# A change to a kernel

A Trainium2 kernel in raw Bass. Each change is traced through the code before it is run; then its result is given, and at the end why.

## The inputs

The reference program's inputs, by name, type and shape:

~~~text
L0_attn_x: float32 [16, 512, 256]
L0_attn_norm_scale: float32 [256]
L0_attn_norm_bias: float32 [256]
L0_attn_W_in: float32 [256, 1024]
L0_attn_conv_w: float32 [512, 3]
L0_attn_conv_b: float32 [512]
L0_attn_W_dt: float32 [512, 512]
L0_attn_b_dt: float32 [512]
L0_attn_A_log: float32 [512, 16]
L0_attn_D_param: float32 [512]
L0_attn_W_B: float32 [512, 16]
L0_attn_W_C: float32 [512, 16]
L0_attn_W_out: float32 [512, 256]
L0_ffn_gate_weight: float32 [16, 256]
L0_ffn_e_bias: float32 [16]
L0_ffn_gate_proj: float32 [16, 128, 256]
L0_ffn_up_proj: float32 [16, 128, 256]
L0_ffn_down_proj: float32 [16, 256, 128]
L0_c: float32 [16, 256]
L0_wmod: float32 [256, 1536]
~~~

## The kernel

This version passes the check below. Parts that the changes do not touch are left out, as marked.

~~~python
from contextlib import ExitStack
import concourse.bass as bass
from concourse import mybir
F32 = mybir.dt.float32
BF16 = mybir.dt.bfloat16
ALU = mybir.AluOpType
ACT = mybir.ActivationFunctionType
AX = mybir.AxisListType
P = 128
ENGINES = ("tensor", "vector", "scalar", "gpsimd", "sync")
class Token:
    def __init__(self, engine, part, sem, step):
        self.engine, self.part, self.sem, self.step = engine, part, sem, step
        self.waited = False
        self.count = 0
class Program:
    def __init__(self, nc, sems, dma_sems):
        self.nc, self.sems, self.dma_sems = nc, sems, dma_sems
        self.parts = []
    def begin(self, loop=None):
        self.parts.append({"loop": loop, "queue": {e: [] for e in ENGINES}, "tokens": []})
    def op(self, engine, emit, after=()):
        part = self.parts[-1]
        tok = Token(engine, len(self.parts) - 1, self.sems[engine], 1)
        self._queue(part, engine, emit, after, tok)
        return tok
    def before(self, *names):
        return [Token(n, -1, self.sems.get(n) or self.dma_sems[n], 1) for n in names]
    def dma(self, engine, stream, emit, after=()):
        part = self.parts[-1]
        tok = Token(engine, len(self.parts) - 1, self.dma_sems[stream], 16)
        tok.waited = True
        self._queue(part, engine, emit, after, tok)
        return tok
    def _queue(self, part, engine, emit, after, tok):
        flat = []
        for t in after:
            flat += [t] if isinstance(t, Token) else list(t or ())
        after = flat
        part["queue"][engine].append((emit, after, tok))
        part["tokens"].append(tok)
        for t in after:
            t.waited = True
    def close(self):
        totals = {}
        for part in self.parts:
            last = {}
            for t in part["tokens"]:
                last[t.sem] = t
            for t in last.values():
                t.waited = True
            local = {}
            for t in part["tokens"]:
                if t.waited:
                    local[t.sem] = local.get(t.sem, 0) + t.step
                    t.count = local[t.sem]
            part["base"] = dict(totals)
            part["per_turn"] = local
            turns = 1 if part["loop"] is None else part["loop"][1] - part["loop"][0]
            for s, n in local.items():
                totals[s] = totals.get(s, 0) + n * turns
        self.totals = totals
    def replay(self, eng, engine):
        for index, part in enumerate(self.parts):
            if part["loop"] is None:
                self._run(eng, engine, index, part, None)
            elif part["queue"][engine]:
                with eng.Fori(*part["loop"]) as i:
                    self._run(eng, engine, index, part, i)
    def _run(self, eng, engine, index, part, i):
        seen = {}
        for emit, after, tok in part["queue"][engine]:
# ... lines 73 to 76 left out
            for sem, local in need.items():
# ... lines 78 to 85 left out
                elif value:
                    eng.wait_ge(sem, value)
            made = emit(eng, i)
            if tok.waited:
                made.then_inc(tok.sem, tok.step)
def interleave(*streams):
    done = [0] * len(streams)
    live = list(range(len(streams)))
    while live:
        k = min(live, key=lambda s: (done[s] + 1) / streams[s][1])
        try:
            next(streams[k][0])
            done[k] += 1
        except StopIteration:
            live.remove(k)
def build(nc, d, out):
    NB, T, H = d["L0_attn_x"].shape
    INNER = d["L0_attn_W_dt"].shape[0]
    NS = d["L0_attn_A_log"].shape[1]
    E, I, _ = d["L0_ffn_gate_proj"].shape
    NMOD = 6
    TT, HK, DK = T // P, H // P, INNER // P
    BC = 2 * NS
    SPLIT = 3
    NGRP, GRP = 4, E // 4
    EPS = 1e-5
    NEG = -3.0e38
    UNITS_HALF = NS
    RING, BC_RING = 6, 3
    FULL = P // 4
    assert BC == FULL and I == P and E <= FULL and DK == 4 and TT * H == 2 * T
    ctx = ExitStack()
    with ctx:
        def sb(name, shape, dt=F32):
            return ctx.enter_context(nc.sbuf_tensor(name, shape, dt))
# ... lines 121 to 124 left out
        gate_t = sb("gate_t", [P, E, HK, I])
        up_t = sb("up_t", [P, E, HK, I])
        down_t = sb("down_t", [I, E, H])
        router_t = sb("router_t", [P, HK, E])
        ident = sb("ident", [P, P])
        sel = sb("sel", [SPLIT * FULL, BC, P], BF16)
# ... lines 131 to 139 left out
        minus_half = sb("minus_half", [P, TT])
        xt = sb("xt", [P, TT, H])
        ht = sb("ht", [P, TT, H])
        z = sb("z", [P, TT, H])
        x1 = sb("x1", [P, TT, H])
        xn_t = sb("xn_t", [P, HK, T])
        h2_t = sb("h2_t", [P, HK, T])
        mod_row = sb("mod_row", [P, 4, H])
        gb_row = sb("gb_row", [P, H])
        mod_col = sb("mod_col", [P, 2 * HK])
        xb = sb("xb", [P, DK, T])
        gz = sb("gz", [P, DK, T])
        dt = sb("dt", [P, DK, T])
        dtx = sb("dtx", [P, DK, T])
        unit = sb("unit", [P, RING, 2, T])
        b_bc = sb("b_bc", [P, BC_RING, T])
        c_bc = sb("c_bc", [P, BC_RING, T])
        conv = sb("conv", [P, 2, T])
        tnh = sb("tnh", [P, 2, T])
        bc_stack = sb("bc_stack", [SPLIT * FULL, T], BF16)
        w_stack = sb("w_stack", [SPLIT * FULL, T], BF16)
        rest = sb("rest", [SPLIT * FULL, T])
        second = sb("second", [SPLIT * FULL, T], BF16)
        act = sb("act", [P, 2, T])
        etanh = sb("etanh", [P, T])
        st = sb("st", [P, TT, 6])
        mv = sb("mv", [P, TT, 2])
        ve = sb("ve", [P, TT])
        rstd = sb("rstd", [P, TT])
        st2 = sb("st2", [P, TT, 6])
# ... lines 170 to 191 left out
        r_den = sb("r_den", [P, TT])
        r_rec = sb("r_rec", [P, TT])
        w3 = sb("w3", [P, TT, SPLIT * FULL])
        flat = unit[:, :, :, :].rearrange("p r a t -> p (r a t)")
        wmod = flat[:, 0:2 * NMOD * H].rearrange("p (k n) -> p k n", k=2)
        stage = [flat[:, q * 4 * H:(q + 1) * 4 * H] for q in range(3, 6)]
        c_t = dtx[:, 0, 0:2 * NB].rearrange("p (k b) -> p k b", k=2)
        c_th = dtx[:, 0, 64:64 + 2 * NB].rearrange("p (k b) -> p k b", k=2)
        c_si = dtx[:, 0, 128:128 + 2 * NB].rearrange("p (k b) -> p k b", k=2)
        modr = dt[0:NB, :, :].rearrange("p a t -> p (a t)")
        gabs = gz[0:NB, 0, 0:H]
        gsgn = gz[0:NB, 1, 0:H]
        ybank = ctx.enter_context(nc.psum_tensor("ybank", [P, 2, T], F32))
        mbank = ctx.enter_context(nc.psum_tensor("mbank", [P, 2, T], F32))
        abank = [ctx.enter_context(nc.psum_tensor(f"abank{k}", [P, T], F32)) for k in range(2)]
        wbank = [ctx.enter_context(nc.psum_tensor(f"wbank{k}", [P, T], F32)) for k in range(2)]
        mod_dram = nc.dram_tensor("mod_scratch", (NB, NMOD * H), F32, kind="Internal").ap()
        sems = {e: ctx.enter_context(nc.semaphore(f"done_{e}")) for e in ENGINES}
        dma_sems = {s: ctx.enter_context(nc.semaphore(f"dma_{s}")) for s in
                    ("weights", "stage0", "stage1", "stage2", "x", "mods", "gb", "cols", "out")}
        pr = Program(nc, sems, dma_sems)
        def pe(emit, *after):
            return pr.op("tensor", emit, after)
        def ve_(emit, *after):
            return pr.op("vector", emit, after)
        def pause(*after):
            ve_(lambda e, i: e.memset(mark[:, :], 0.0), *after)
        def sc(emit, *after):
            return pr.op("scalar", emit, after)
        def po(emit, *after):
            return pr.op("gpsimd", emit, after)
        last = {}
        work = {"turn": 0, "free": [None, None]}
        def fill(matmuls, *after):
            k = work["turn"] % 2
            work["turn"] += 1
            work["k"] = k
            tok = None
            for n, m in enumerate(matmuls):
                waits = (*after, work["free"][k]) if n == 0 else ()
                tok = pe(lambda e, i, m=m, b=wbank[k]: m(e, i, b), *waits)
            return wbank[k], tok
        def freed(tok):
            work["free"][work["k"]] = tok
            return tok
        def setup():
            loads = []
            def load(dst, src):
                loads.append(pr.dma("sync", "weights", lambda e, i: e.dma_start(dst, src)))
            for k in range(2):
# ... lines 242 to 279 left out
            last["halved"] = ve_(lambda e, i: e.tensor_scalar(a_neg[:, :, :], a_neg[:, :, :], -1.0, None, ALU.mult), t)
# ... lines 281 to 311 left out
            for n, (src, dst, split) in enumerate(chunks):
# ... lines 313 to 334 left out
                free[n % 3] = m
        def norm_rows(src, dst, stats, after, free_dst):
            s_, m_, v_, r_ = stats
            toks = [ve_(lambda e, i, t=t: e.bn_stats(s_[:, t, :], src[:, t, :]), after) for t in range(TT)]
            pause(toks[-1])
            toks = [ve_(lambda e, i, t=t: e.bn_aggr(m_[:, t, :], s_[:, t, :])) for t in range(TT)]
            t1 = ve_(lambda e, i: e.tensor_scalar(v_[:, :], m_[:, :, 1], EPS, None, ALU.add), toks[-1])
            t2 = po(lambda e, i: e.tensor_tensor(r_[:, :], v_[:, :], minus_half[:, :], ALU.pow), t1, last["const"])
            yield
            for t in range(TT):
                tok = ve_(lambda e, i, t=t: e.tensor_scalar(dst[:, t, :], src[:, t, :], m_[:, t, 0:1], r_[:, t:t + 1],
                                                            ALU.subtract, ALU.mult), t2, free_dst)
            last["normed"] = tok
            yield
        def split3(bank, filled, stack, free_stack):
            a = sc(lambda e, i: e.activation(stack[:, :], bank[0:SPLIT * FULL, :], ACT.Copy), filled, free_stack)
            r = freed(ve_(lambda e, i: e.tensor_tensor(rest[:, :], bank[0:SPLIT * FULL, :], stack[:, :], ALU.subtract),
                          a, last.get("rest")))
            s2 = sc(lambda e, i: e.activation(second[:, :], rest[:, :], ACT.Copy), r)
            p1 = sc(lambda e, i: e.activation(stack[FULL:2 * FULL, :], second[FULL:2 * FULL, :], ACT.Copy), s2)
            r2 = po(lambda e, i: e.tensor_tensor(rest[2 * FULL:, :], rest[2 * FULL:, :], second[2 * FULL:, :],
                                                 ALU.subtract), s2)
            done = sc(lambda e, i: e.activation(stack[2 * FULL:, :], rest[2 * FULL:, :], ACT.Copy), r2, p1)
            last["rest"] = done
            return done
        def front():
            x_in, mods = d["L0_attn_x"], mod_dram
            row = lambda i: 0 if i is None else i
            def x_row(i):
                v = x_in.rearrange("b (t p) h -> p b t h", p=P)
                return v[:, bass.ds(row(i), 1), :, :].rearrange("p b t h -> p (b t) h")
            def mod_slice(i, a, b):
                return mods[bass.ds(row(i), 1), a:b]
# ... lines 368 to 374 left out
            t = po(lambda e, i: e.tensor_tensor(ht[:, :, :], ht[:, :, :], bcast(1), ALU.mult), last["normed"], md)
            t = po(lambda e, i: e.tensor_tensor(ht[:, :, :], ht[:, :, :], bcast(0), ALU.add), t)
            last["h"] = t
            yield
            yield from norm_rows(ht, z, (st, mv, ve, rstd), t, last.get("z_read"))
            normed = last["normed"]
            for k in range(HK):
                bank, m = fill([lambda e, i, b, t=t_, k=k: e.transpose(
                    b[:, t * P:(t + 1) * P], z[:, t, k * P:(k + 1) * P], ident[:, :]) for t_ in range(TT)],
                    normed, last["ident"])
                last["z_read"] = m
                xn = freed(sc(lambda e, i, k=k, bank=bank: e.activation(
                    xn_t[:, k, :], bank[:, :], ACT.Identity, bias=n_bias[:, k:k + 1], scale=n_scale[:, k:k + 1]),
                    m, last.get("xn_read")))
                yield
            for m_ in range(2 * DK):
                bank, m = fill([lambda e, i, b, k=k, m_=m_: e.matmul(
                    b[:, :], w_in[:, k, m_ * P:(m_ + 1) * P], xn_t[:, k, :], start=k == 0, stop=k == HK - 1)
                    for k in range(HK)], xn)
                last["xn_read"] = m
                if m_ < DK:
                    q, cv, th = m_, conv[:, m_ % 2, :], tnh[:, m_ % 2, :]
                    t0 = sc(lambda e, i, q=q, cv=cv, bank=bank: e.activation(
                        cv, bank[:, :], ACT.Identity, bias=conv_b[:, q:q + 1], scale=conv_w[:, q, 1:2]),
                        m, last.get(f"conv{q % 2}"), last["halved"])
                    t0 = ve_(lambda e, i, q=q, cv=cv, bank=bank: e.scalar_tensor_tensor(
                        out=cv[:, 1:T], in0=bank[:, 0:T - 1], scalar=conv_w[:, q, 0:1], in1=cv[:, 1:T],
                        op0=ALU.mult, op1=ALU.add), t0, last["halved"])
                    t0 = freed(ve_(lambda e, i, q=q, cv=cv, bank=bank: e.scalar_tensor_tensor(
                        out=cv[:, 0:T - 1], in0=bank[:, 1:T], scalar=conv_w[:, q, 2:3], in1=cv[:, 0:T - 1],
                        op0=ALU.mult, op1=ALU.add), t0))
                    t1 = sc(lambda e, i, cv=cv, th=th: e.activation(th, cv, ACT.Tanh), t0, last.get(f"tnh{q % 2}"))
                    t1 = ve_(lambda e, i, q=q, cv=cv, th=th: e.scalar_tensor_tensor(
                        out=xb[:, q, :], in0=th, scalar=1.0, in1=cv, op0=ALU.add, op1=ALU.mult), t1)
                    last[f"conv{q % 2}"] = last[f"tnh{q % 2}"] = last["xb"] = t1
                else:
                    q, th = m_ - DK, tnh[:, m_ % 2, :]
# ... lines 412 to 434 left out
            last["dt"] = t2
            last["dtx"] = po(lambda e, i: e.tensor_tensor(dtx[:, :, :], dt[:, :, :], xb[:, :, :], ALU.mult), t2, last["xb"])
            yield
        def scan():
            NU = 2 * UNITS_HALF
            u_done, b_done, c_done, scan_done, g_done, add_done, sum_done = {}, {}, {}, {}, {}, {}, {}
            def broadcast(k):
                n, s = k % NS, k % BC_RING
                for rowi, dst, made, free in ((n, b_bc, b_done, u_done.get(k - BC_RING)),
                                              (NS + n, c_bc, c_done, g_done.get(k - BC_RING))):
                    free = free or last.get("bring")
                    bank, m = fill([lambda e, i, b, rowi=rowi: e.matmul(
                        b[:, :], sel[:, rowi, :], bc_stack[:, :], start=True, stop=True)], last["bc"], last["sel"])
                    last["bc_read"] = m
                    made[k] = freed(sc(lambda e, i, dst=dst, s=s, bank=bank: e.activation(
                        dst[:, s, :], bank[:, :], ACT.Copy), m, free))
            def drive(k):
                q, r, s = k // NS, k % RING, k % BC_RING
                u_done[k] = po(lambda e, i: e.tensor_tensor(
                    unit[:, r, :, :], dtx[:, 2 * q:2 * q + 2, :], b_bc[:, s:s + 1, :].to_broadcast([P, 2, T]), ALU.mult),
                    b_done[k], last["dtx"], sum_done.get(k // 2 - RING // 2) or last.get("sums"))
            def recur(k):
                q, n, r = k // NS, k % NS, k % RING
                for a in range(2):
                    ex = sc(lambda e, i, a=a: e.activation(
                        abank[a][:, :], dt[:, 2 * q + a, :], ACT.Exp, scale=a_neg[:, 2 * q + a, n:n + 1]),
                        last["dt"], scan_done.get((k - 1, a)) or last.get("scans"))
                    scan_done[k, a] = ve_(lambda e, i, a=a: e.tensor_tensor_scan(
                        unit[:, r, a, :], abank[a][:, :], unit[:, r, a, :], 0.0, ALU.mult, ALU.add), ex, u_done[k])
                last["dtexp"] = ex
            def times_c(k):
                r, s = k % RING, k % BC_RING
                g_done[k] = ve_(lambda e, i: e.tensor_tensor(
                    unit[:, r, :, :], unit[:, r, :, :], c_bc[:, s:s + 1, :].to_broadcast([P, 2, T]), ALU.mult),
                    scan_done[k, 1], c_done[k])
            def add_pair(k):
                q, p = k // NS, k // 2
                r0, r1 = (k - 1) % RING, k % RING
                add_done[p] = po(lambda e, i: e.tensor_tensor(
                    unit[:, r0, :, :], unit[:, r0, :, :], unit[:, r1, :, :], ALU.add), g_done[k])
                first, final = k % NS == 1, k % NS == NS - 1
                for a in range(2):
                    sum_done[p] = pe(lambda e, i, a=a: e.matmul(
                        ybank[:, a, :], ident[:, :], unit[:, r0, a, :], start=first, stop=final),
                        add_done[p], last.get("y_read") if first else None)
            def finish(q):
                s = sum_done[(q + 1) * NS // 2 - 1]
                for a in range(2):
                    m = 2 * q + a
                    t0 = ve_(lambda e, i, a=a, m=m: e.scalar_tensor_tensor(
                        out=xb[:, m, :], in0=xb[:, m, :], scalar=d_par[:, m:m + 1], in1=ybank[:, a, :],
                        op0=ALU.mult, op1=ALU.add), s)
                    last["y_read"] = t0
                    last["y2"] = ve_(lambda e, i, m=m: e.tensor_tensor(
                        dt[:, m, :], xb[:, m, :], gz[:, m, :], ALU.mult), t0, last["dtexp"])
            broadcast(0)
            broadcast(1)
            drive(0)
            yield
            for k in range(NU):
                if k + 2 < NU:
                    broadcast(k + 2)
                if k + 1 < NU:
                    drive(k + 1)
                recur(k)
                if k >= 1:
                    times_c(k - 1)
                if k >= 2 and k % 2 == 0:
                    add_pair(k - 1)
                if k == NS + 1:
                    pass
                if k == NS:
                    finish(0)
                yield
            times_c(NU - 1)
            add_pair(NU - 1)
            finish(1)
            last["bring"] = g_done[NU - 1]
            last["scans"] = scan_done[NU - 1, 1]
            last["sums"] = sum_done[NU // 2 - 1]
            last["dtx_read"] = u_done[NU - 1]
            yield
        def project():
            out_t = None
            for t in range(TT):
                for k in range(DK):
                    out_t = pe(lambda e, i, t=t, k=k: e.matmul(
                        ybank[:, :, :].rearrange("p a n -> p (a n)")[:, t * H:(t + 1) * H],
                        dt[:, k, t * P:(t + 1) * P], w_out[:, k, :],
                        start=(k == 0 and t % 2 == 0), stop=(k == DK - 1), skip_group_check=True),
                        last["y2"], last["y_read"], last["halved"])
            last["y2_read"] = out_t
            yb = ybank[:, :, :].rearrange("p a (t h) -> p (a t) h", h=H)
            t0 = ve_(lambda e, i: e.tensor_tensor(ht[:, :, :], yb, ht[:, :, :], ALU.add), out_t, last["h"])
            last["y_read"] = t0
            t0 = po(lambda e, i: e.tensor_tensor(ht[:, :, :], ht[:, :, :],
                                                 mod_row[:, 2:3, :].to_broadcast([P, TT, H]), ALU.mult), t0)
            last["x1"] = po(lambda e, i: e.tensor_tensor(x1[:, :, :], xt[:, :, :], ht[:, :, :], ALU.add),
                            t0, last.get("moe_add"))
            yield
        def route(shift):
            row = lambda i: (NB - 1) if i is None else i - shift
            src = lambda i, a, b: mod_dram[bass.ds(row(i), 1), a:b]
            gb = pr.dma("sync", "gb", lambda e, i: e.dma_start(
# ... lines 539 to 608 left out
            last["w3_read"] = m
            last["w"] = split3(bank, m, w_stack, last.get("w_read"))
            yield
        def experts(shift):
            row = lambda i: (NB - 1) if i is None else i - shift
            mb = mbank[:, :, :].rearrange("p a n -> p (a n)")
            a_done = {}
            def down(e_, tiles):
                for t in tiles:
                    last["down"] = pe(lambda e, i, t=t: e.matmul(
                        mb[:, t * H:(t + 1) * H], act[:, e_ % 2, t * P:(t + 1) * P], down_t[:, e_, :],
                        start=(e_ == 0 and t % 2 == 0), stop=(e_ == E - 1), skip_group_check=True),
                        a_done[e_], last.get("moe_read"))
            down_done = {}
            for e_ in range(E):
                a = act[:, e_ % 2, :]
                bank, m = fill([lambda e, i, b, k=k: e.matmul(
                    b[:, :], gate_t[:, e_, k, :], h2_t[:, k, :], start=k == 0, stop=k == HK - 1)
                    for k in range(HK)], last["h2"])
                t0 = sc(lambda e, i, bank=bank: e.activation(etanh[:, :], bank[:, :], ACT.Tanh, scale=0.5),
                        m, last.get("etanh_read"))
                t1 = freed(ve_(lambda e, i, a=a, bank=bank: e.scalar_tensor_tensor(
                    out=a, in0=etanh[:, :], scalar=1.0, in1=bank[:, :], op0=ALU.add, op1=ALU.mult),
                    t0, down_done.get(e_ - 2) or last.get("down")))
                last["etanh_read"] = t1
                if e_:
                    down(e_ - 1, (0, 1))
                yield
                bank, m = fill([lambda e, i, b, k=k: e.matmul(
                    b[:, :], up_t[:, e_, k, :], h2_t[:, k, :], start=k == 0, stop=k == HK - 1)
                    for k in range(HK)])
                last["h2_read"] = m
                t1 = freed(ve_(lambda e, i, a=a, bank=bank: e.tensor_tensor(a, a, bank[:, :], ALU.mult), m, t1))
                if e_:
                    down(e_ - 1, (2, 3))
                    down_done[e_ - 1] = last["down"]
                yield
                bank, m = fill([lambda e, i, b: e.matmul(
                    b[:, :], sel[:, e_, :], w_stack[:, :], start=True, stop=True)], last["w"])
                last["w_read"] = m
                a_done[e_] = freed(ve_(lambda e, i, a=a, bank=bank: e.tensor_tensor(a, a, bank[:, :], ALU.mult), m, t1))
                yield
            down(E - 1, (0, 1, 2, 3))
            mo = mbank[:, :, :].rearrange("p a (t h) -> p (a t) h", h=H)
            t0 = ve_(lambda e, i: e.tensor_tensor(z2[:, :, :], mo, gb_row[:, :].rearrange(
                "p (a h) -> p a h", a=1).to_broadcast([P, TT, H]), ALU.mult), last["down"], last["gb"],
                last["z2_read"], last.get("out"))
            last["moe_read"] = last["gb_read"] = t0
            t0 = po(lambda e, i: e.tensor_tensor(z2[:, :, :], z2[:, :, :], x1[:, :, :], ALU.add), t0)
            last["moe_add"] = t0
            last["out"] = last["z2_read"] = pr.dma("sync", "out", lambda e, i: e.dma_start(
                out.rearrange("b (t p) h -> p b t h", p=P)[:, bass.ds(row(i), 1), :, :].rearrange(
                    "p b t h -> p (b t) h"), z2[:, :, :]), [t0])
            yield
        z2 = sb("z2", [P, TT, H])
        F, R, S, M = 21, 10, 34, 49
        pr.begin()
        setup()
        for g in (front, scan, project):
            for _ in g():
                pass
        if work["turn"] % 2:
            work["turn"] += 1
        pr.begin(loop=(1, NB))
        turn0 = work["turn"]
        work["free"] = [pr.before("scalar", "vector")] * 2
        for name in ("ident", "sel", "const", "mod", "halved"):
            last[name] = None
        for name, who in (("h2_read", "tensor"), ("w_read", "tensor"), ("down", "tensor"), ("w3_read", "tensor"),
                          ("moe_read", "vector"), ("gb_read", "vector"), ("etanh_read", "vector"),
                          ("h2", "scalar"), ("moe_add", "gpsimd"), ("z2_read", "out"), ("out", "out")):
            last[name] = pr.before(who)
        interleave((front(), F), (route(1), R))
        interleave((scan(), S), (experts(1), M))
        for _ in project():
            pass
        work["turn"] += (work["turn"] - turn0) % 2
        assert (work["turn"] - turn0) % 2 == 0, "the work banks take turns evenly in the loop"
        pr.begin()
        for g in (route(0), experts(0)):
            for _ in g:
                pass
        pr.close()
        ctx.enter_context(nc.allow_non_contiguous_dma(reason="small vectors onto partitions"))
        block = ctx.enter_context(nc.Block())
        @block.tensor
        def _(eng):
            pr.replay(eng, "tensor")
        @block.vector
        def _(eng):
            pr.replay(eng, "vector")
        @block.scalar
        def _(eng):
            pr.replay(eng, "scalar")
        @block.gpsimd
        def _(eng):
            pr.replay(eng, "gpsimd")
        @block.sync
        def _(eng):
            pr.replay(eng, "sync")
            eng.wait_ge(dma_sems["out"], pr.totals[dma_sems["out"]])
_INS = ['L0_attn_x', 'L0_attn_norm_scale', 'L0_attn_norm_bias', 'L0_attn_W_in', 'L0_attn_conv_w', 'L0_attn_conv_b',
        'L0_attn_W_dt', 'L0_attn_b_dt', 'L0_attn_A_log', 'L0_attn_D_param', 'L0_attn_W_B', 'L0_attn_W_C',
        'L0_attn_W_out', 'L0_ffn_gate_weight', 'L0_ffn_e_bias', 'L0_ffn_gate_proj', 'L0_ffn_up_proj',
        'L0_ffn_down_proj', 'L0_c', 'L0_wmod']
def kernel(**inputs):
# ... lines 715 to 720 left out
    for name in _INS:
        a = _np.ascontiguousarray(inputs[name])
        arrays[f"in_{name}_dram"] = a
        aps[name] = nc.dram_tensor(f"in_{name}_dram", a.shape, _mybir.dt.from_np(a.dtype), kind="ExternalInput").ap()
    shape = inputs["L0_attn_x"].shape
    out = nc.dram_tensor("out_0_dram", shape, _mybir.dt.float32, kind="ExternalOutput").ap()
# ... lines 727 to 730 left out
~~~

## The check

Each version is built for the chip and then run in the instruction-level simulator with its race detector on. The run must end, and the outputs must be finite and agree with the reference within bounds. A version can fail by a data race, a semaphore race, a deadlock, NaN or inf, wrong values, a read of memory that it has not written, or a refusal by the build. The simulator fills memory that was never written with NaN and refuses most reads of bytes that still belong to an earlier tile.

## Change 1, to the kernel above

~~~diff
--- before.py
+++ after.py
@@ -33,10 +33,7 @@
         self._queue(part, engine, emit, after, tok)
         return tok
     def _queue(self, part, engine, emit, after, tok):
-        flat = []
-        for t in after:
-            flat += [t] if isinstance(t, Token) else list(t or ())
-        after = flat
+        after = flat(after)
         part["queue"][engine].append((emit, after, tok))
         part["tokens"].append(tok)
         for t in after:
@@ -88,6 +85,10 @@
             made = emit(eng, i)
             if tok.waited:
                 made.then_inc(tok.sem, tok.step)
+def flat(tokens):
+    if isinstance(tokens, Token):
+        return [tokens]
+    return [t for x in tokens or () for t in flat(x)]
 def interleave(*streams):
     done = [0] * len(streams)
     live = list(range(len(streams)))
@@ -111,7 +112,8 @@
     EPS = 1e-5
     NEG = -3.0e38
     UNITS_HALF = NS
-    RING, BC_RING = 6, 3
+    RING, BC_RING, MOE_RING = 8, 4, 4
+    HT = T // 2
     FULL = P // 4
     assert BC == FULL and I == P and E <= FULL and DK == 4 and TT * H == 2 * T
     ctx = ExitStack()
@@ -140,9 +142,7 @@
         minus_half = sb("minus_half", [P, TT])
         xt = sb("xt", [P, TT, H])
         ht = sb("ht", [P, TT, H])
-        z = sb("z", [P, TT, H])
         x1 = sb("x1", [P, TT, H])
-        xn_t = sb("xn_t", [P, HK, T])
         h2_t = sb("h2_t", [P, HK, T])
         mod_row = sb("mod_row", [P, 4, H])
         gb_row = sb("gb_row", [P, H])
@@ -154,14 +154,15 @@
         unit = sb("unit", [P, RING, 2, T])
         b_bc = sb("b_bc", [P, BC_RING, T])
         c_bc = sb("c_bc", [P, BC_RING, T])
-        conv = sb("conv", [P, 2, T])
-        tnh = sb("tnh", [P, 2, T])
+        conv, tnh, xn_t = unit[:, 0, :, :], unit[:, 1, :, :], unit[:, 3, :, :]
+        z = unit[:, 2, :, :].rearrange("p a t -> p (a t)").rearrange("p (t h) -> p t h", h=H)
         bc_stack = sb("bc_stack", [SPLIT * FULL, T], BF16)
         w_stack = sb("w_stack", [SPLIT * FULL, T], BF16)
         rest = sb("rest", [SPLIT * FULL, T])
         second = sb("second", [SPLIT * FULL, T], BF16)
-        act = sb("act", [P, 2, T])
-        etanh = sb("etanh", [P, T])
+        act = sb("act", [P, MOE_RING, HT])
+        etanh = sb("etanh", [P, 2, HT])
+        w_all = sb("w_all", [P, 2, HT])
         st = sb("st", [P, TT, 6])
         mv = sb("mv", [P, TT, 2])
         ve = sb("ve", [P, TT])
@@ -192,9 +193,9 @@
         r_den = sb("r_den", [P, TT])
         r_rec = sb("r_rec", [P, TT])
         w3 = sb("w3", [P, TT, SPLIT * FULL])
-        flat = unit[:, :, :, :].rearrange("p r a t -> p (r a t)")
-        wmod = flat[:, 0:2 * NMOD * H].rearrange("p (k n) -> p k n", k=2)
-        stage = [flat[:, q * 4 * H:(q + 1) * 4 * H] for q in range(3, 6)]
+        ring = unit[:, :, :, :].rearrange("p r a t -> p (r a t)")
+        wmod = ring[:, 0:2 * NMOD * H].rearrange("p (k n) -> p k n", k=2)
+        stage = [ring[:, q * 4 * H:(q + 1) * 4 * H] for q in range(3, 6)]
         c_t = dtx[:, 0, 0:2 * NB].rearrange("p (k b) -> p k b", k=2)
         c_th = dtx[:, 0, 64:64 + 2 * NB].rearrange("p (k b) -> p k b", k=2)
         c_si = dtx[:, 0, 128:128 + 2 * NB].rearrange("p (k b) -> p k b", k=2)
@@ -202,9 +203,9 @@
         gabs = gz[0:NB, 0, 0:H]
         gsgn = gz[0:NB, 1, 0:H]
         ybank = ctx.enter_context(nc.psum_tensor("ybank", [P, 2, T], F32))
-        mbank = ctx.enter_context(nc.psum_tensor("mbank", [P, 2, T], F32))
+        mbank = ctx.enter_context(nc.psum_tensor("mbank", [P, T], F32))
         abank = [ctx.enter_context(nc.psum_tensor(f"abank{k}", [P, T], F32)) for k in range(2)]
-        wbank = [ctx.enter_context(nc.psum_tensor(f"wbank{k}", [P, T], F32)) for k in range(2)]
+        wbank = [ctx.enter_context(nc.psum_tensor(f"wbank{k}", [P, T], F32)) for k in range(3)]
         mod_dram = nc.dram_tensor("mod_scratch", (NB, NMOD * H), F32, kind="Internal").ap()
         sems = {e: ctx.enter_context(nc.semaphore(f"done_{e}")) for e in ENGINES}
         dma_sems = {s: ctx.enter_context(nc.semaphore(f"dma_{s}")) for s in
@@ -221,18 +222,20 @@
         def po(emit, *after):
             return pr.op("gpsimd", emit, after)
         last = {}
-        work = {"turn": 0, "free": [None, None]}
-        def fill(matmuls, *after):
-            k = work["turn"] % 2
-            work["turn"] += 1
+        rings = {"wide": (0, 1, 2), "experts": (0, 1), "rows": (2,)}
+        work = {"turn": 0, "free": [None] * 3, "k": 0}
+        def fill(matmuls, *after, ring="wide"):
+            banks = rings[ring]
+            k = banks[work["turn"] % len(banks)]
+            work["turn"] += len(banks) > 1
             work["k"] = k
             tok = None
             for n, m in enumerate(matmuls):
                 waits = (*after, work["free"][k]) if n == 0 else ()
                 tok = pe(lambda e, i, m=m, b=wbank[k]: m(e, i, b), *waits)
             return wbank[k], tok
-        def freed(tok):
-            work["free"][work["k"]] = tok
+        def freed(tok, k=None):
+            work["free"][work["k"] if k is None else k] = tok
             return tok
         def setup():
             loads = []
@@ -358,6 +361,7 @@
             last["rest"] = done
             return done
         def front():
+            work["turn"] = 0
             x_in, mods = d["L0_attn_x"], mod_dram
             row = lambda i: 0 if i is None else i
             def x_row(i):
@@ -376,7 +380,7 @@
             t = po(lambda e, i: e.tensor_tensor(ht[:, :, :], ht[:, :, :], bcast(0), ALU.add), t)
             last["h"] = t
             yield
-            yield from norm_rows(ht, z, (st, mv, ve, rstd), t, last.get("z_read"))
+            yield from norm_rows(ht, z, (st, mv, ve, rstd), t, (last.get("z_read"), last.get("sums")))
             normed = last["normed"]
             for k in range(HK):
                 bank, m = fill([lambda e, i, b, t=t_, k=k: e.transpose(
@@ -385,7 +389,7 @@
                 last["z_read"] = m
                 xn = freed(sc(lambda e, i, k=k, bank=bank: e.activation(
                     xn_t[:, k, :], bank[:, :], ACT.Identity, bias=n_bias[:, k:k + 1], scale=n_scale[:, k:k + 1]),
-                    m, last.get("xn_read")))
+                    m, last.get("xn_read"), last.get("sums")))
                 yield
             for m_ in range(2 * DK):
                 bank, m = fill([lambda e, i, b, k=k, m_=m_: e.matmul(
@@ -396,14 +400,14 @@
                     q, cv, th = m_, conv[:, m_ % 2, :], tnh[:, m_ % 2, :]
                     t0 = sc(lambda e, i, q=q, cv=cv, bank=bank: e.activation(
                         cv, bank[:, :], ACT.Identity, bias=conv_b[:, q:q + 1], scale=conv_w[:, q, 1:2]),
-                        m, last.get(f"conv{q % 2}"), last["halved"])
+                        m, last.get(f"conv{q % 2}"), last["halved"], last.get("sums"))
                     t0 = ve_(lambda e, i, q=q, cv=cv, bank=bank: e.scalar_tensor_tensor(
                         out=cv[:, 1:T], in0=bank[:, 0:T - 1], scalar=conv_w[:, q, 0:1], in1=cv[:, 1:T],
                         op0=ALU.mult, op1=ALU.add), t0, last["halved"])
                     t0 = freed(ve_(lambda e, i, q=q, cv=cv, bank=bank: e.scalar_tensor_tensor(
                         out=cv[:, 0:T - 1], in0=bank[:, 1:T], scalar=conv_w[:, q, 2:3], in1=cv[:, 0:T - 1],
                         op0=ALU.mult, op1=ALU.add), t0))
-                    t1 = sc(lambda e, i, cv=cv, th=th: e.activation(th, cv, ACT.Tanh), t0, last.get(f"tnh{q % 2}"))
+                    t1 = sc(lambda e, i, cv=cv, th=th: e.activation(th, cv, ACT.Tanh), t0, last.get(f"tnh{q % 2}"), last.get("sums"))
                     t1 = ve_(lambda e, i, q=q, cv=cv, th=th: e.scalar_tensor_tensor(
                         out=xb[:, q, :], in0=th, scalar=1.0, in1=cv, op0=ALU.add, op1=ALU.mult), t1)
                     last[f"conv{q % 2}"] = last[f"tnh{q % 2}"] = last["xb"] = t1
@@ -435,24 +439,30 @@
             last["dt"] = t2
             last["dtx"] = po(lambda e, i: e.tensor_tensor(dtx[:, :, :], dt[:, :, :], xb[:, :, :], ALU.mult), t2, last["xb"])
             yield
-        def scan():
+        def scan(experts=None):
             NU = 2 * UNITS_HALF
+            work["turn"] = 0
             u_done, b_done, c_done, scan_done, g_done, add_done, sum_done = {}, {}, {}, {}, {}, {}, {}
-            def broadcast(k):
+            def broadcast(k, part):
+                if k >= NU:
+                    return
                 n, s = k % NS, k % BC_RING
-                for rowi, dst, made, free in ((n, b_bc, b_done, u_done.get(k - BC_RING)),
-                                              (NS + n, c_bc, c_done, g_done.get(k - BC_RING))):
-                    free = free or last.get("bring")
-                    bank, m = fill([lambda e, i, b, rowi=rowi: e.matmul(
-                        b[:, :], sel[:, rowi, :], bc_stack[:, :], start=True, stop=True)], last["bc"], last["sel"])
-                    last["bc_read"] = m
-                    made[k] = freed(sc(lambda e, i, dst=dst, s=s, bank=bank: e.activation(
-                        dst[:, s, :], bank[:, :], ACT.Copy), m, free))
+                rowi, dst, made, free = ((n, b_bc, b_done, u_done.get(k - BC_RING)),
+                                         (NS + n, c_bc, c_done, g_done.get(k - BC_RING)))[part]
+                free = free or last.get("bring")
+                bank, m = fill([lambda e, i, b: e.matmul(
+                    b[:, :], sel[:, rowi, :], bc_stack[:, :], start=True, stop=True)], last["bc"], last["sel"],
+                    ring="rows")
+                last["bc_read"] = m
+                made[k] = freed(sc(lambda e, i: e.activation(dst[:, s, :], bank[:, :], ACT.Copy), m, free))
             def drive(k):
+                if k >= NU:
+                    return
                 q, r, s = k // NS, k % RING, k % BC_RING
                 u_done[k] = po(lambda e, i: e.tensor_tensor(
                     unit[:, r, :, :], dtx[:, 2 * q:2 * q + 2, :], b_bc[:, s:s + 1, :].to_broadcast([P, 2, T]), ALU.mult),
-                    b_done[k], last["dtx"], sum_done.get(k // 2 - RING // 2) or last.get("sums"))
+                    b_done[k], last["dtx"], sum_done.get(k // 2 - RING // 2) or last.get("sums"),
+                    last["tnh0"], last["tnh1"])
             def recur(k):
                 q, n, r = k // NS, k % NS, k % RING
                 for a in range(2):
@@ -463,20 +473,28 @@
                         unit[:, r, a, :], abank[a][:, :], unit[:, r, a, :], 0.0, ALU.mult, ALU.add), ex, u_done[k])
                 last["dtexp"] = ex
             def times_c(k):
+                if not 0 <= k < NU:
+                    return
                 r, s = k % RING, k % BC_RING
                 g_done[k] = ve_(lambda e, i: e.tensor_tensor(
                     unit[:, r, :, :], unit[:, r, :, :], c_bc[:, s:s + 1, :].to_broadcast([P, 2, T]), ALU.mult),
                     scan_done[k, 1], c_done[k])
             def add_pair(k):
-                q, p = k // NS, k // 2
                 r0, r1 = (k - 1) % RING, k % RING
-                add_done[p] = po(lambda e, i: e.tensor_tensor(
-                    unit[:, r0, :, :], unit[:, r0, :, :], unit[:, r1, :, :], ALU.add), g_done[k])
+                if k % 2 and 0 <= k < NU:
+                    add_done[k // 2] = po(lambda e, i: e.tensor_tensor(
+                        unit[:, r0, :, :], unit[:, r0, :, :], unit[:, r1, :, :], ALU.add), g_done[k])
+            def sum_pair(k):
+                if not (k % 2 and 0 <= k < NU):
+                    return
+                p, r0 = k // 2, (k - 1) % RING
                 first, final = k % NS == 1, k % NS == NS - 1
                 for a in range(2):
                     sum_done[p] = pe(lambda e, i, a=a: e.matmul(
                         ybank[:, a, :], ident[:, :], unit[:, r0, a, :], start=first, stop=final),
                         add_done[p], last.get("y_read") if first else None)
+                if final:
+                    finish(k // NS)
             def finish(q):
                 s = sum_done[(q + 1) * NS // 2 - 1]
                 for a in range(2):
@@ -487,33 +505,35 @@
                     last["y_read"] = t0
                     last["y2"] = ve_(lambda e, i, m=m: e.tensor_tensor(
                         dt[:, m, :], xb[:, m, :], gz[:, m, :], ALU.mult), t0, last["dtexp"])
-            broadcast(0)
-            broadcast(1)
+            for k in range(3):
+                broadcast(k, 0)
+                broadcast(k, 1)
             drive(0)
-            yield
-            for k in range(NU):
-                if k + 2 < NU:
-                    broadcast(k + 2)
-                if k + 1 < NU:
-                    drive(k + 1)
-                recur(k)
-                if k >= 1:
-                    times_c(k - 1)
-                if k >= 2 and k % 2 == 0:
-                    add_pair(k - 1)
-                if k == NS + 1:
-                    pass
-                if k == NS:
-                    finish(0)
-                yield
-            times_c(NU - 1)
-            add_pair(NU - 1)
-            finish(1)
+            drive(1)
+            if experts:
+                experts.weigh(0)
+            for k in range(NU + 4):
+                if k < NU:
+                    recur(k)
+                broadcast(k + 3, 0)
+                if experts:
+                    experts.scale(k - 1)
+                    experts.products(k)
+                broadcast(k + 3, 1)
+                if experts:
+                    experts.gate(k)
+                    experts.down(k - 1)
+                    experts.weigh(k + 1)
+                times_c(k - 1)
+                if experts:
+                    experts.combine(k)
+                add_pair(k - 2)
+                drive(k + 2)
+                sum_pair(k - 3)
             last["bring"] = g_done[NU - 1]
             last["scans"] = scan_done[NU - 1, 1]
             last["sums"] = sum_done[NU // 2 - 1]
             last["dtx_read"] = u_done[NU - 1]
-            yield
         def project():
             out_t = None
             for t in range(TT):
@@ -531,7 +551,6 @@
                                                  mod_row[:, 2:3, :].to_broadcast([P, TT, H]), ALU.mult), t0)
             last["x1"] = po(lambda e, i: e.tensor_tensor(x1[:, :, :], xt[:, :, :], ht[:, :, :], ALU.add),
                             t0, last.get("moe_add"))
-            yield
         def route(shift):
             row = lambda i: (NB - 1) if i is None else i - shift
             src = lambda i, a, b: mod_dram[bass.ds(row(i), 1), a:b]
@@ -609,85 +628,109 @@
             last["w3_read"] = m
             last["w"] = split3(bank, m, w_stack, last.get("w_read"))
             yield
-        def experts(shift):
-            row = lambda i: (NB - 1) if i is None else i - shift
-            mb = mbank[:, :, :].rearrange("p a n -> p (a n)")
-            a_done = {}
-            def down(e_, tiles):
-                for t in tiles:
-                    last["down"] = pe(lambda e, i, t=t: e.matmul(
-                        mb[:, t * H:(t + 1) * H], act[:, e_ % 2, t * P:(t + 1) * P], down_t[:, e_, :],
-                        start=(e_ == 0 and t % 2 == 0), stop=(e_ == E - 1), skip_group_check=True),
-                        a_done[e_], last.get("moe_read"))
-            down_done = {}
-            for e_ in range(E):
-                a = act[:, e_ % 2, :]
-                bank, m = fill([lambda e, i, b, k=k: e.matmul(
-                    b[:, :], gate_t[:, e_, k, :], h2_t[:, k, :], start=k == 0, stop=k == HK - 1)
-                    for k in range(HK)], last["h2"])
-                t0 = sc(lambda e, i, bank=bank: e.activation(etanh[:, :], bank[:, :], ACT.Tanh, scale=0.5),
-                        m, last.get("etanh_read"))
-                t1 = freed(ve_(lambda e, i, a=a, bank=bank: e.scalar_tensor_tensor(
-                    out=a, in0=etanh[:, :], scalar=1.0, in1=bank[:, :], op0=ALU.add, op1=ALU.mult),
-                    t0, down_done.get(e_ - 2) or last.get("down")))
-                last["etanh_read"] = t1
-                if e_:
-                    down(e_ - 1, (0, 1))
-                yield
-                bank, m = fill([lambda e, i, b, k=k: e.matmul(
-                    b[:, :], up_t[:, e_, k, :], h2_t[:, k, :], start=k == 0, stop=k == HK - 1)
-                    for k in range(HK)])
+        class Experts:
+            def __init__(self, shift):
+                self.row = lambda i: (NB - 1) if i is None else i - shift
+                self.up, self.act, self.w, self.downs, self.bank = {}, {}, {}, {}, {}
+            def ok(self, s):
+                return 0 <= s < 2 * E
+            def weigh(self, s):
+                if not self.ok(s):
+                    return
+                e_, h = s % E, s // E
+                bank, m = fill([lambda e, i, b: e.matmul(
+                    b[:, 0:HT], sel[:, e_, :], w_stack[:, h * HT:(h + 1) * HT], start=True, stop=True)], last["w"],
+                    ring="rows")
+                last["w_read"] = m
+                self.w[s] = freed(sc(lambda e, i: e.activation(w_all[:, s % 2, :], bank[:, 0:HT], ACT.Copy), m,
+                                     self.act.get(s - 2) or last.get("act")))
+            def products(self, s):
+                if not self.ok(s):
+                    return
+                e_, x = s % E, slice(s // E * HT, (s // E + 1) * HT)
+                bank, m = fill([lambda e, i, b, k=k, c=c, w=w: e.matmul(
+                    b[:, c * HT:(c + 1) * HT], w[:, e_, k, :], h2_t[:, k, x], start=k == 0, stop=k == HK - 1)
+                    for c, w in enumerate((gate_t, up_t)) for k in range(HK)], last["h2"], ring="experts")
                 last["h2_read"] = m
-                t1 = freed(ve_(lambda e, i, a=a, bank=bank: e.tensor_tensor(a, a, bank[:, :], ALU.mult), m, t1))
-                if e_:
-                    down(e_ - 1, (2, 3))
-                    down_done[e_ - 1] = last["down"]
-                yield
-                bank, m = fill([lambda e, i, b: e.matmul(
-                    b[:, :], sel[:, e_, :], w_stack[:, :], start=True, stop=True)], last["w"])
-                last["w_read"] = m
-                a_done[e_] = freed(ve_(lambda e, i, a=a, bank=bank: e.tensor_tensor(a, a, bank[:, :], ALU.mult), m, t1))
-                yield
-            down(E - 1, (0, 1, 2, 3))
-            mo = mbank[:, :, :].rearrange("p a (t h) -> p (a t) h", h=H)
-            t0 = ve_(lambda e, i: e.tensor_tensor(z2[:, :, :], mo, gb_row[:, :].rearrange(
-                "p (a h) -> p a h", a=1).to_broadcast([P, TT, H]), ALU.mult), last["down"], last["gb"],
-                last["z2_read"], last.get("out"))
-            last["moe_read"] = last["gb_read"] = t0
-            t0 = po(lambda e, i: e.tensor_tensor(z2[:, :, :], z2[:, :, :], x1[:, :, :], ALU.add), t0)
-            last["moe_add"] = t0
-            last["out"] = last["z2_read"] = pr.dma("sync", "out", lambda e, i: e.dma_start(
-                out.rearrange("b (t p) h -> p b t h", p=P)[:, bass.ds(row(i), 1), :, :].rearrange(
-                    "p b t h -> p (b t) h"), z2[:, :, :]), [t0])
-            yield
+                self.bank[s] = (bank, work["k"], m)
+            def gate(self, s):
+                if not self.ok(s):
+                    return
+                bank, k, m = self.bank[s]
+                self.bank[s] += (sc(lambda e, i: e.activation(etanh[:, s % 2, :], bank[:, 0:HT], ACT.Tanh, scale=0.5),
+                                    m, last.get(f"etanh{s % 2}")),)
+            def combine(self, s):
+                if not self.ok(s):
+                    return
+                bank, k, m, t0 = self.bank[s]
+                a = act[:, s % MOE_RING, :]
+                t1 = ve_(lambda e, i: e.scalar_tensor_tensor(
+                    out=a, in0=etanh[:, s % 2, :], scalar=1.0, in1=bank[:, 0:HT], op0=ALU.add, op1=ALU.mult),
+                    t0, self.downs.get(s - MOE_RING) or last.get("down"))
+                last[f"etanh{s % 2}"] = t1
+                self.up[s] = freed(ve_(lambda e, i: e.tensor_tensor(a, a, bank[:, HT:2 * HT], ALU.mult), t1), k)
+            def scale(self, s):
+                if not self.ok(s):
+                    return
+                a = act[:, s % MOE_RING, :]
+                self.act[s] = ve_(lambda e, i: e.tensor_tensor(a, a, w_all[:, s % 2, :], ALU.mult),
+                                  self.up[s], self.w[s])
+                last["act"] = self.act[s]
+            def down(self, s):
+                if not self.ok(s):
+                    return
+                e_, h = s % E, s // E
+                for t in range(TT // 2):
+                    last["down"] = self.downs[s] = pe(lambda e, i, t=t: e.matmul(
+                        mbank[:, t * H:(t + 1) * H], act[:, s % MOE_RING, t * P:(t + 1) * P], down_t[:, e_, :],
+                        start=(e_ == 0 and t == 0), stop=(e_ == E - 1), skip_group_check=True),
+                        self.act[s], last.get("moe_read"))
+                if e_ == E - 1:
+                    self.finish(h)
+            def finish(self, h):
+                tiles = slice(h * TT // 2, (h + 1) * TT // 2)
+                mo = mbank[:, :].rearrange("p (t h) -> p t h", h=H)
+                t0 = ve_(lambda e, i: e.tensor_tensor(z2[:, tiles, :], mo, gb_row[:, :].rearrange(
+                    "p (a h) -> p a h", a=1).to_broadcast([P, TT // 2, H]), ALU.mult), last["down"], last["gb"],
+                    last["z2_read"], last.get("out"))
+                last["moe_read"] = last["gb_read"] = t0
+                t0 = po(lambda e, i: e.tensor_tensor(z2[:, tiles, :], z2[:, tiles, :], x1[:, tiles, :], ALU.add), t0)
+                last["moe_add"] = t0
+                if h == 1:
+                    last["out"] = last["z2_read"] = pr.dma("sync", "out", lambda e, i: e.dma_start(
+                        out.rearrange("b (t p) h -> p b t h", p=P)[:, bass.ds(self.row(i), 1), :, :].rearrange(
+                            "p b t h -> p (b t) h"), z2[:, :, :]), [t0])
         z2 = sb("z2", [P, TT, H])
-        F, R, S, M = 21, 10, 34, 49
         pr.begin()
         setup()
-        for g in (front, scan, project):
-            for _ in g():
-                pass
-        if work["turn"] % 2:
-            work["turn"] += 1
+        for _ in front():
+            pass
+        scan()
+        project()
         pr.begin(loop=(1, NB))
-        turn0 = work["turn"]
-        work["free"] = [pr.before("scalar", "vector")] * 2
+        work["free"] = [pr.before("scalar", "vector")] * 3
         for name in ("ident", "sel", "const", "mod", "halved"):
             last[name] = None
         for name, who in (("h2_read", "tensor"), ("w_read", "tensor"), ("down", "tensor"), ("w3_read", "tensor"),
-                          ("moe_read", "vector"), ("gb_read", "vector"), ("etanh_read", "vector"),
+                          ("moe_read", "vector"), ("gb_read", "vector"), ("etanh0", "vector"), ("etanh1", "vector"),
+                          ("act", "vector"),
                           ("h2", "scalar"), ("moe_add", "gpsimd"), ("z2_read", "out"), ("out", "out")):
             last[name] = pr.before(who)
-        interleave((front(), F), (route(1), R))
-        interleave((scan(), S), (experts(1), M))
-        for _ in project():
+        interleave((front(), 21), (route(1), 10))
+        scan(Experts(1))
+        project()
+        pr.begin()
+        for _ in route(0):
             pass
-        work["turn"] += (work["turn"] - turn0) % 2
-        assert (work["turn"] - turn0) % 2 == 0, "the work banks take turns evenly in the loop"
-        pr.begin()
-        for g in (route(0), experts(0)):
-            for _ in g:
-                pass
+        last_row = Experts(0)
+        last_row.weigh(0)
+        for s in range(2 * E + 1):
+            last_row.scale(s - 1)
+            last_row.products(s)
+            last_row.gate(s)
+            last_row.combine(s)
+            last_row.down(s - 1)
+            last_row.weigh(s + 1)
         pr.close()
         ctx.enter_context(nc.allow_non_contiguous_dma(reason="small vectors onto partitions"))
         block = ctx.enter_context(nc.Block())
~~~

### Trace

1. The diff in order:
   - `_queue` calls a new recursive `flat(tokens)`.
   - `RING` goes 6→8, `BC_RING` 3→4; `MOE_RING` = 4 and `HT = T // 2` are new.
   - `z`, `xn_t`, `conv`, `tnh` become views of `unit` slots 2, 3, 0, 1. `act` and `etanh` are reshaped, `w_all` is added, and the local `flat` is renamed `ring`.
   - `mbank` shrinks to one bank; `wbank` grows to three.
   - `fill` takes a named ring; `freed` takes an optional k.
   - `front` resets the turn and adds `last.get("sums")` waits.
   - `scan` is no longer a generator. `broadcast` is split into parts 0 and 1, lookahead is three, and expert stages are placed between them.
   - `project` loses its yield. `experts` becomes class `Experts`, working on half rows.
   - The `before` names and the tail loop follow.

2. Shapes. `M` = 49 = 3E + 1 gives E = 16; `S` = 34 = NU + 2 gives NU = 32 and NS = 16. T = 512 and H = 256 fit the asserts and the one-bank work tiles. PSUM: `ybank` 2 + `mbank` 1 + `abank` 2 + `wbank` 3 = 8 banks, exactly the eight that exist. SBUF per partition: unit +8 KiB, b/c rings +4, `w_all` +2, the four views −16: a net fall. Space closes.

3. `flat`. Is a nested tuple such as `(last.get("z_read"), last.get("sums"))` handled? The new function recurses and treats None as empty, so yes. A use of the old local name in the unprinted setup lines cannot be excluded, but none is visible.

4. Aliased views in the prologue. Setup has `wmod` in slots 0–2 and `stage` in 3–5. `z` (slot 2) is written after `ht`, which waits on `md`, the modulation load; the token chain inside setup is left out. `xn_t` (slot 3) and `conv` wait on a PE token `m` issued after setup's PE work, and the Trainium skill states that matmuls complete in program order. For PE readers of the stages this closes; other readers are not printed.

5. The views against `scan`. `drive` adds `last["tnh0"], last["tnh1"]`, and `last["dtx"]` follows the gate and dt work. In the next row the writers of `z`, `xn_t`, `conv` and `tnh` wait on `sums`. `drive(j)` asks for `sum_done[j//2 - 4]`. For j = 8, recorded at k = 6, pair 0 was summed by `sum_pair(1)` at k = 4, so the entry exists. For j = 30, at k = 28, pair 11 (unit 23) was recorded at k = 26. Closed.

6. Expert rings. `products(s)` takes wbank 0 or 1; `combine(s)` frees it with the saved k, so s = 2 waits for `up[0]`. Gate and up groups share a bank, but the gate group stops before the up group's `start` clears only bits, so its data stays. `gate(s)` waits on `combine(s-2)` through `etanh{s%2}`. `weigh(k+1)` asks for `act[k-1]`, recorded by `scale(k-1)` earlier in the same iteration. `combine(s)` asks for `downs[s-4]`, recorded at k = s − 3. In `mbank`, only t = 0 of e_ = 0 has `start`; t = 1 finds clear bits and overwrites. `down(16)` waits on `moe_read` from `finish(0)`. All present.

7. The b ring. `broadcast(k+3, 0)` writes slot (k+3)%4 and asks for `u_done[k-1]`. `drive(k-1)` was recorded at iteration k − 3 (or before the loop), so the entry exists: m = 4 at k = 1 finds `u_done[0]`. Closed.

8. The c ring. Does `broadcast(k+3, 1)` find `g_done[k-1]`? The lookup is `g_done.get(k - BC_RING)` with m = k + 3, hence `g_done.get(k-1)`. The only writer of that entry is `times_c(k-1)`, called in iteration k **after** `broadcast(k + 3, 1)`:
   - k = 0: m = 3, slot 3, `g_done.get(-1)` is None; first use, harmless.
   - k = 1: m = 4, slot 0; `g_done` is still empty, because `times_c(0)` comes lower in this iteration. None is returned, and `free or last.get("bring")` gives None in the prologue.
   - k = 16: m = 19, slot 3; `g_done[15]` is not yet recorded, again None.
   - k = 28: m = 31, slot 3; `g_done[27]` is not yet recorded.
   The removed code had lookahead two with three slots: `broadcast(k+2)` asked for `g_done[k-1]` before `times_c(k-1)` as well, by the printed order. This looks equal to the passing order, so that count needs resolving.

9. Resolution: in the old loop at k = 1, `broadcast(3)` asked for `g_done.get(0)` and `times_c(0)` also came later, so the explicit wait was missing there too. The question is then which indirect chain protected it. Old scalar order at k: c copy, then the exps of `recur(k)`; the c copy at k = 1 followed exp(0), and vector `times_c(0)` came after scan(1), which waits on exp(1), queued **after** the c copy on ScalarE. That chain orders the copy before the read of slot 0: deterministic, yet it would overwrite c(0) with c(3). Since n for m = 3 differs from n for m = 0, the values would be wrong, contradicting a passing version. Recheck of the slots: m = 3, `BC_RING` 3, slot 0; `times_c(0)` reads slot 0. The Python order of the printed old code does give that, so either the old result lay within bounds or the explanation is not in these lines; the printed new code must be judged by its own order.

10. New order at k = 1. ScalarE: exp(1,0), exp(1,1), b copy m = 4, c copy m = 4 into slot 0. VectorE: scan(1,0), scan(1,1), `times_c(0)` reading slot 0. The c copy waits only on its PE matmul, whose free token is the b copy on bank 2. `times_c(0)` waits on `scan_done[0,1]` and `c_done[0]`, an older copy. The scans wait on exps queued **before** the c copy. No token leads from `times_c(0)` to the copy or from the copy to `times_c(0)`. With expert work in the loop, the PE matmul sits behind `products(k)`, which waits for `combine(k-2)`, recorded after `times_c(k-3)`: still not `times_c(k-1)`. The write and the read of c_bc slot 0 are unordered, and a write landing first would give unit 0 the row of unit 4.

11. Remaining places. `finish(0)` runs inside `sum_pair(15)` at k = 18, and `sum_pair(17)` at k = 20 waits on its `y_read`. The tail loop keeps `scale`, `products`, `down` in a usable order. No cyclic wait appears.

12. Weighing. The c-ring conflict already arises in the prologue's scan at k = 1 and repeats at each later refill of the ring within that scan. It is a ScalarE write against a VectorE read with no semaphore between them, which a race detector should report before values are compared. Wrong values are the second possibility. The forecast is a data race on `c_bc`.

Verdict before the run: it fails with a data race (chance of passing: 7 in 100).

### Result

The version failed with a data race.

~~~text
RaceCondition: Single-core race (core 0)
WRITE(c_bc) without proper synchronization with prior op READ(c_bc) which is DVE instruction #79, but this WRITE is only synchronized with DVE instructions through #76.
Prior Instruction I-1798 : DVE TensorTensor wait:S[done_vector]>=53 out=[dt.float32@unit_set:[[8192, 128], [1, 1024]]] in=[dt.float32@unit_set:[[8192, 128], [1, 1024]], dt.float32@c_bc_set:[[2048, 128], [0, 2], [1, 512]]] op=AluOpType.mult 
Current Instruction I-3584 : ACT Activation wait:S[done_tensor]>=52 out=[dt.float32@c_bc_set:[[2048, 128], [1, 512]]] in=[dt.float32@wbank2_set:[[512, 128], [1, 512]], 0, 1, 0] func=ActivationFunctionType.Copy  update:S[done_scalar]++1
~~~

## Trying a fix

Step 10 holds: DVE #79 is `times_c(0)` reading `c_bc` slot 0, #76 is `scan_done[0, 1]`, and the ACT write is unit 4's copy. `g_done[k-1]` must be recorded before `broadcast(k + 3, 1)`, so `times_c(k - 1)` moves above it; the ring size and lookahead stay.

~~~diff
--- before.py
+++ after.py
@@ -520,4 +520,5 @@
                     experts.scale(k - 1)
                     experts.products(k)
+                times_c(k - 1)
                 broadcast(k + 3, 1)
                 if experts:
@@ -525,5 +526,4 @@
                     experts.down(k - 1)
                     experts.weigh(k + 1)
-                times_c(k - 1)
                 if experts:
                     experts.combine(k)
~~~

From k = 1 on, each c copy for unit k + 3 now finds `g_done[k-1]`, the last reader of its slot. The moved product needs only `scan_done[k-1, 1]` and `c_done[k-1]`, both recorded earlier, so every wait still points backward and no cycle forms. No space is added. The remaining risk is a second fault that the early stop hid, in the loop's expert stages or in aliases whose writers or readers are left out. Chance of passing: 84 in 100.

The patched version passed the check.

The pass confirms that the token is recorded before the c copy looks it up; the patched version was not run on a chip. It cures the fault with one needed edge: the copy, and `gate(k)` queued behind it on ScalarE, can no longer run ahead of the product. Ring depths and lookahead stay. By the printed code, moving `broadcast(k + 3, 1)` below `times_c(k - 1)` would supply the same edge.

## Why change 1 failed

The deciding rule is the code's own token lookup: `.get` returns only a token already recorded, and None adds no wait. In the kernel before change 1 the lookup also came too early. There the copy preceded the exps in ScalarE's queue, so scan(k) ordered the copy before the read. The Trainium skill calls unsynchronised access by independent engines a real hazard, so a chip could multiply by the wrong row (not run).

The trace in hindsight. Steps 8 and 10 decided it and hold: the lookup precedes the only writer of `g_done[k-1]`, and the exps that the scans wait on stand before the copy. The result confirms the prologue pair at k = 1 that step 12 put first.

Step 9 left a doubt that this result does not settle. By the printed order, the kernel before change 1 refilled the slot before its read at k = 1, in a fixed order, so it had no race there. Its pass shows only agreement within bounds, not that the right row was used (not run separately).

Steps 3 and 4 leaned on left-out setup lines. The patched version's pass settles those doubts for the simulator. The trace named no second fault, and the run of the patched version showed none.

To carry over. When ring depth, lookahead or call order changes in code that looks up release tokens with `.get`, check at the first reuse that the releasing call has already recorded its token. If not, check whether some other wait or queue order still puts the last read before the refill. An order the other way round, as in the kernel before change 1, gives no race but leaves the wrong row to be read, and moving the copy past the exps removed even that order.
